# A change to a kernel

A Trainium2 kernel in Tile. Each change is traced through the code before it is run; then its result is given, and at the end why.

## The inputs

The reference program's inputs, by name, type and shape:

~~~text
x: float32 [2, 1024, 256]
cond_2048: float32 [2, 512]
itok_S_0_1023: int32 [1024]
cond_1024: float32 [2, 256]
mask_BxSx1_fk1: float32 [2, 1024, 1]
mask_BxS_ff1: float32 [2, 1024]
L0_cond_ln_w: float32 [256]
L0_cond_ln_b: float32 [256]
L0_cond_Wq: float32 [256, 256]
L0_cond_bq: float32 [256]
L0_cond_Wk: float32 [256, 256]
L0_cond_bk: float32 [256]
L0_cond_Wv: float32 [256, 256]
L0_cond_bv: float32 [256]
L0_cond_W_emb: float32 [512, 512]
L0_cond_b_emb: float32 [512]
L0_cond_ln2_w: float32 [256]
L0_cond_ln2_b: float32 [256]
L0_cond_W_out: float32 [256, 256]
L0_cond_b_out: float32 [256]
L1_cond_W_ada: float32 [512, 768]
L1_cond_b_ada: float32 [768]
L1_cond_gamma: float32 [256]
L1_cond_beta: float32 [256]
L1_cond_W_in: float32 [256, 1024]
L1_cond_conv_w: float32 [512, 1, 4]
L1_cond_conv_b: float32 [512]
L1_cond_W_xp: float32 [512, 96]
L1_cond_W_dt: float32 [64, 512]
L1_cond_b_dt: float32 [512]
L1_cond_A_log: float32 [512, 16]
L1_cond_D_param: float32 [512]
L1_cond_W_out: float32 [512, 256]
L2_cond_norm1_g: float32 [256]
L2_cond_norm1_b: float32 [256]
L2_cond_norm2_g: float32 [256]
L2_cond_norm2_b: float32 [256]
L2_cond_Wx: float32 [512, 256]
L2_cond_bx: float32 [512]
L2_cond_Wz: float32 [512, 256]
L2_cond_bz: float32 [512]
L2_cond_Wf: float32 [256, 512]
L2_cond_bf: float32 [256]
L2_cond_Wada: float32 [768, 512]
L2_cond_bada: float32 [768]
L2_cond_Wc1: float32 [512, 512]
L2_cond_bc1: float32 [512]
L2_cond_Wc2: float32 [512, 512]
L2_cond_bc2: float32 [512]
L2_cond_Wdbc1: float32 [96, 512]
L2_cond_Wdt1: float32 [512, 64]
L2_cond_bdt1: float32 [512]
L2_cond_Alog1: float32 [512, 16]
L2_cond_Dp1: float32 [512]
L2_cond_Wdbc2: float32 [96, 512]
L2_cond_Wdt2: float32 [512, 64]
L2_cond_bdt2: float32 [512]
L2_cond_Alog2: float32 [512, 16]
L2_cond_Dp2: float32 [512]
L3_cond_norm_w: float32 [256]
L3_cond_norm_b: float32 [256]
L3_cond_q_w: float32 [256, 256]
L3_cond_q_b: float32 [256]
L3_cond_k_w: float32 [256, 256]
L3_cond_k_b: float32 [256]
L3_cond_v_w: float32 [256, 256]
L3_cond_v_b: float32 [256]
L3_cond_emb_w: float32 [512, 512]
L3_cond_emb_b: float32 [512]
L3_cond_sb_norm_w: float32 [256]
L3_cond_sb_norm_b: float32 [256]
L3_cond_out_w: float32 [256, 256]
L3_cond_out_b: float32 [256]
~~~

## The kernel

This version passes the check below.

~~~python
from contextlib import ExitStack
import numpy as np
import concourse.bass as bass
import concourse.tile as tile
from concourse import mybir
from concourse._compat import with_exitstack
from concourse.masks import make_identity
F32 = mybir.dt.float32
I32 = mybir.dt.int32
AF = mybir.ActivationFunctionType
ALU = mybir.AluOpType
AX = mybir.AxisListType
PSUM = bass.MemoryType.PSUM
DRAM = bass.MemoryType.DRAM
P = 128
B, T, D = 2, 1024, 256
NB = T // P
E = 512
NM = E // P
NS = 16
R = 64
TH = 512
HD0 = 32
NG = 4
HD3 = 16
EPS = 1e-5
def _vec(v):
    return np.asarray(v).reshape(-1, P).T
def _mat(w):
    w = np.asarray(w)
    return w.reshape(-1, P, w.shape[1]).transpose(1, 0, 2)
def _per_channel(w):
    w = np.asarray(w).reshape(E, -1)
    return w.reshape(NM, P, -1).transpose(1, 0, 2).reshape(P, -1)
def _flat(*parts):
    return np.concatenate([np.asarray(p).reshape(P, -1) for p in parts], axis=1)
def _tall(w):
    w = np.asarray(w)
    return np.concatenate([w, np.zeros((P - w.shape[0], w.shape[1]), w.dtype)], axis=0)
def _interleave_bc(w):
    w = np.asarray(w)
    bc = w[:, R:].reshape(w.shape[0], 2, NS).transpose(0, 2, 1).reshape(w.shape[0], 2 * NS)
    return np.concatenate([w[:, :R], bc], axis=1)
def _pad_heads(w, at=None):
    w = np.asarray(w)
    w = w.reshape(-1, D // HD3, HD3)
    out = np.zeros((w.shape[0], D // HD3, 32), w.dtype)
    out[:, :, :HD3] = w
    if at is not None:
        out[:, :, HD3 + at] = 1.0
    return out.reshape(w.shape[0], -1)
def _columns(a):
    parts = {
        "ln_w": _vec(a["L0_cond_ln_w"]),
        "ln_b": _vec(a["L0_cond_ln_b"]),
        "bk": _vec(a["L0_cond_bk"]),
        "b_emb": _vec(a["L0_cond_b_emb"]),
        "ln2_w": _vec(a["L0_cond_ln2_w"]),
        "ln2_b": _vec(a["L0_cond_ln2_b"]),
        "b_ada1": _vec(a["L1_cond_b_ada"]),
        "gamma": _vec(a["L1_cond_gamma"]),
        "beta": _vec(a["L1_cond_beta"]),
        "conv_w": _per_channel(a["L1_cond_conv_w"]),
        "conv_b": _vec(a["L1_cond_conv_b"]),
        "bdt_0": _vec(a["L1_cond_b_dt"]),
        "D_0": _vec(a["L1_cond_D_param"]),
        "bz": _vec(a["L2_cond_bz"]),
        "bx": _vec(a["L2_cond_bx"]),
        "norm2_g": _vec(a["L2_cond_norm2_g"]),
        "norm2_b": _vec(a["L2_cond_norm2_b"]),
        "bc1": _vec(a["L2_cond_bc1"]),
        "bc2": _vec(a["L2_cond_bc2"]),
        "bdt_1": _vec(a["L2_cond_bdt1"]),
        "bdt_2": _vec(a["L2_cond_bdt2"]),
        "D_1": _vec(a["L2_cond_Dp1"]),
        "D_2": _vec(a["L2_cond_Dp2"]),
        "norm_w": _vec(a["L3_cond_norm_w"]),
        "norm_b": _vec(a["L3_cond_norm_b"]),
        "q_b": _vec(_pad_heads(np.asarray(a["L3_cond_q_b"])[None], 1)),
        "k_b": _vec(_pad_heads(np.asarray(a["L3_cond_k_b"])[None], 0)),
        "emb_b": _vec(a["L3_cond_emb_b"]),
        "sb_w": _vec(a["L3_cond_sb_norm_w"]),
        "sb_b": _vec(a["L3_cond_sb_norm_b"]),
        "A_0": _per_channel(a["L1_cond_A_log"]),
        "A_1": _per_channel(a["L2_cond_Alog1"]),
        "A_2": _per_channel(a["L2_cond_Alog2"]),
    }
    offs, n = {}, 0
    for k, v in parts.items():
        offs[k] = n
        n += v.shape[1]
    return offs, np.concatenate(list(parts.values()), axis=1)
def _layout(a):
    offs, cols = _columns(a)
    cond = np.asarray(a["cond_2048"])
    masks = [
        np.asarray(a["mask_BxSx1_fk1"]).reshape(B, T),
        np.asarray(a["mask_BxS_ff1"]).reshape(B, T),
    ]
    g = lambda name: np.asarray(a[name])
    arrays = {
        "x": g("x"),
        "idx": g("itok_S_0_1023").reshape(NB, P).T,
        "cond": cond.reshape(B, E // P, P).transpose(2, 1, 0),
        "cols": cols,
        "mask_rows": np.stack(masks),
        "mask_cols": np.concatenate([m.reshape(B * NB, P).T for m in masks], axis=1),
        "rows": np.concatenate(
            [
                g("L0_cond_bq"), g("L0_cond_bv"), g("L0_cond_b_out"),
                g("L1_cond_b_ada")[2 * D :],
                g("L2_cond_norm1_g"), g("L2_cond_norm1_b"), g("L2_cond_bada"), g("L2_cond_bf"),
                g("L3_cond_v_b"), g("L3_cond_out_b"),
            ]
        ),
        "w0": _flat(*(_mat(a[f"L0_cond_{n}"]) for n in ("Wq", "Wk", "Wv", "W_out"))),
        "w1a": _flat(_mat(a["L1_cond_W_in"])),
        "w1b": _flat(
            _mat(_interleave_bc(a["L1_cond_W_xp"])), _tall(a["L1_cond_W_dt"]), _mat(a["L1_cond_W_out"])
        ),
        "w2a": _flat(_mat(g("L2_cond_Wz").T), _mat(g("L2_cond_Wx").T)),
        "w2b": _flat(_mat(g("L2_cond_Wc1").T)),
        "w2c": _flat(_mat(g("L2_cond_Wc2").T)),
        "w2d": _flat(
            _mat(_interleave_bc(g("L2_cond_Wdbc1").T)), _mat(_interleave_bc(g("L2_cond_Wdbc2").T)),
            _tall(g("L2_cond_Wdt1").T), _tall(g("L2_cond_Wdt2").T), _mat(g("L2_cond_Wf").T),
        ),
        "w3a": _flat(_mat(_pad_heads(a["L3_cond_q_w"])), _mat(_pad_heads(a["L3_cond_k_w"]))),
        "w3b": _flat(_mat(a["L3_cond_v_w"]), _mat(a["L3_cond_out_w"])),
        "we0": _flat(_mat(a["L0_cond_W_emb"])),
        "we1": _flat(_mat(a["L1_cond_W_ada"])),
        "we2": _flat(_mat(g("L2_cond_Wada").T)),
        "we3": _flat(_mat(a["L3_cond_emb_w"])),
    }
    return offs, {k: np.ascontiguousarray(v) for k, v in arrays.items()}
@with_exitstack
def blocks_kernel(ctx: ExitStack, tc: tile.TileContext, d: dict, out: bass.AP, offs: dict):
    nc = tc.nc
    keep = ctx.enter_context(tc.tile_pool(name="keep", bufs=1))
    small = ctx.enter_context(tc.tile_pool(name="small", bufs=2))
    dram = ctx.enter_context(tc.tile_pool(name="scratch", bufs=2, space=DRAM))
    x_sb = keep.tile([P, B * NB, D], F32, name="x_sb")
    for b in range(B):
        for h in range(2):
            k0 = b * NB + h * (NB // 2)
            nc.sync.dma_start(
                x_sb[:, k0 : k0 + NB // 2, :],
                d["x"][b, h * TH : (h + 1) * TH, :].rearrange("(k p) d -> p k d", p=P),
            )
    cols = keep.tile([P, d["cols"].shape[1]], F32, name="cols")
    nc.scalar.dma_start(cols, d["cols"])
    cond = keep.tile([P, E // P, B], F32, name="cond")
    nc.scalar.dma_start(cond, d["cond"])
    mcols = keep.tile([P, 2 * B * NB], F32, name="mcols")
    nc.scalar.dma_start(mcols, d["mask_cols"])
    idx = keep.tile([P, NB], I32, name="idx")
    nc.scalar.dma_start(idx, d["idx"])
    ident = keep.tile([P, P], F32, name="ident")
    make_identity(nc, ident)
    def col(name, i=0, n=1):
        return cols[:, offs[name] + i : offs[name] + i + n]
    def load(name, tag, queue=None):
        t = wpool.tile([P, d[name].shape[1]], F32, name=name, tag=tag, bufs=4 if tag == "w8" else 1)
        (queue or nc.sync).dma_start(t, d[name])
        return t
    def bias_rows(pool, at, n, name):
        t = pool.tile([P, n * D], F32, name=name, bufs=1)
        nc.scalar.dma_start(t, d["rows"][at * D : (at + n) * D].partition_broadcast(P))
        return t
    def view(t, at, kb, n):
        return t[:, at : at + kb * n].rearrange("p (k n) -> p k n", n=n)
    a_neg = keep.tile([P, 3, NM, NS], F32, name="a_neg")
    a_flat = a_neg.rearrange("p a m n -> p (a m n)")
    nc.scalar.activation(a_flat, col("A_0", 0, 3 * NM * NS), AF.Exp)
    nc.vector.tensor_scalar(a_flat, a_flat, -1.0, None, ALU.mult)
    def layernorm(dst, src, nb):
        mv = small.tile([P, nb, 2], F32, name="mv")
        for k in range(nb):
            st = small.tile([P, 6], F32, name="st", bufs=4)
            nc.vector.bn_stats(st, src[:, k, :])
            nc.vector.bn_aggr(mv[:, k, :], st)
        rstd = small.tile([P, nb], F32, name="rstd")
        nc.vector.tensor_scalar(rstd, mv[:, :, 1], EPS, None, ALU.add)
        nc.scalar.activation(rstd, rstd, AF.Sqrt)
        nc.vector.reciprocal(rstd, rstd)
        for k in range(nb):
            nc.vector.tensor_scalar(
                dst[:, k, :], src[:, k, :], mv[:, k, 0:1], rstd[:, k : k + 1], ALU.subtract, ALU.mult
            )
    def to_features(src, evac):
        for kb in range(2):
            for h in range(2):
                ps = mm.tile([P, TH], F32, name="ps")
                for i in range(4):
                    nc.tensor.transpose(
                        ps[:, i * P : (i + 1) * P], src[:, h * 4 + i, kb * P : (kb + 1) * P], ident
                    )
                evac(kb, h, ps)
    def half(h):
        return slice(h * TH, (h + 1) * TH)
    def affine(dst, w, b):
        def evac(kb, h, ps):
            nc.scalar.activation(dst[:, kb, half(h)], ps, AF.Identity, bias=b(kb), scale=w(kb))
        return evac
    def linear_f(w, m0, nm, src, kbs, evac, rows=P):
        for m in range(nm):
            for h in range(2):
                ps = mm.tile([P, TH], F32, name="ps")
                for kb in range(kbs):
                    nc.tensor.matmul(
                        ps[:rows, :],
                        lhsT=w[:, kb, m0 + m * rows : m0 + (m + 1) * rows],
                        rhs=src[:, kb, half(h)],
                        start=kb == 0,
                        stop=kb == kbs - 1,
                    )
                evac(m, h, ps[:rows, :])
    def linear_t(w, src, kbs, evac):
        for k in range(0, NB, 2):
            ps = mm.tile([P, TH], F32, name="ps")
            for j in range(2):
                for kb in range(kbs):
                    nc.tensor.matmul(
                        ps[:, j * D : (j + 1) * D],
                        lhsT=src[:, kb, (k + j) * P : (k + j + 1) * P],
                        rhs=w[:, kb, :],
                        start=kb == 0,
                        stop=kb == kbs - 1,
                    )
            evac(k, ps.rearrange("p (j n) -> p j n", j=2))
    def over(row, n):
        return row.unsqueeze(1).to_broadcast([P, n, D])
    def add_residual(b, bias):
        def evac(k, ps):
            t = work.tile([P, 2, D], F32, name="res", bufs=3)
            nc.vector.tensor_tensor(t, ps, over(bias, 2), ALU.add)
            xs = x_sb[:, b * NB + k : b * NB + k + 2, :]
            nc.gpsimd.tensor_tensor(xs, xs, t, ALU.add)
        return evac
    def add_gated(b, gate, src_of):
        def evac(k, ps):
            t = work.tile([P, 2, D], F32, name="res", bufs=3)
            nc.vector.tensor_tensor(t, src_of(k, ps), over(gate, 2), ALU.mult)
            xs = x_sb[:, b * NB + k : b * NB + k + 2, :]
            nc.gpsimd.tensor_tensor(xs, xs, t, ALU.add)
        return evac
    sc = keep.tile([P, E // P, B], F32, name="sc")
    nc.scalar.activation(sc, cond, AF.Silu)
    mods = {
        n: (keep.tile([P, 2, B], F32, name=f"mod_w{n}"), keep.tile([P, 2, B], F32, name=f"mod_b{n}"))
        for n in (0, 1, 3)
    }
    gate1 = keep.tile([P, B, D], F32, name="gate1")
    gate2 = keep.tile([P, B, D], F32, name="gate2")
    w1m = keep.tile([P, B, D], F32, name="w1m")
    b1m = keep.tile([P, B, D], F32, name="b1m")
    def conditioning(pool):
        scb = pool.tile([P, E // P, B, P], F32, name="scb")
        nc.vector.tensor_copy(scb, sc.unsqueeze(3).to_broadcast([P, E // P, B, P]))
        we = {}
        for n in (0, 1, 2, 3):
            t = pool.tile([P, d[f"we{n}"].shape[1]], F32, name=f"we{n}")
            nc.sync.dma_start(t, d[f"we{n}"])
            we[n] = t.rearrange("p (k n) -> p k n", k=E // P)
        r1 = bias_rows(pool, 3, 1, "r1")
        r2 = bias_rows(pool, 4, 5, "r2")
        def as_columns(n, bias, scale_at, shift_at, w, b):
            ps = mm.tile([P, TH], F32, name="ps")
            for m in range(4):
                for kb in range(E // P):
                    nc.tensor.matmul(
                        ps[:, m * B : (m + 1) * B],
                        lhsT=we[n][:, kb, m * P : (m + 1) * P],
                        rhs=sc[:, kb, :],
                        start=kb == 0,
                        stop=kb == E // P - 1,
                    )
            e = small.tile([P, 4, B], F32, name="e")
            nc.vector.tensor_tensor(
                e,
                ps[:, : 4 * B].rearrange("p (m b) -> p m b", b=B),
                col(bias, 0, 4).unsqueeze(2).to_broadcast([P, 4, B]),
                ALU.add,
            )
            scale, shift = e[:, scale_at : scale_at + 2, :], e[:, shift_at : shift_at + 2, :]
            wm, bm = mods[n]
            cb = lambda name: col(name, 0, 2).unsqueeze(2).to_broadcast([P, 2, B])
            nc.vector.scalar_tensor_tensor(wm, scale, 1.0, cb(w), ALU.add, ALU.mult)
            nc.vector.scalar_tensor_tensor(bm, scale, 1.0, cb(b), ALU.add, ALU.mult)
            nc.vector.tensor_tensor(bm, bm, shift, ALU.add)
        def as_rows(n, b, at, width):
            ps = mm.tile([P, TH], F32, name="ps")
            for kb in range(E // P):
                nc.tensor.matmul(
                    ps[:, :width],
                    lhsT=scb[:, kb, b, :],
                    rhs=we[n][:, kb, at : at + width],
                    start=kb == 0,
                    stop=kb == E // P - 1,
                )
            return ps[:, :width]
        as_columns(0, "b_emb", 0, 2, "ln2_w", "ln2_b")
        as_columns(1, "b_ada1", 2, 0, "gamma", "beta")
        as_columns(3, "emb_b", 0, 2, "sb_w", "sb_b")
        for b in range(B):
            nc.vector.tensor_tensor(gate1[:, b, :], as_rows(1, b, 2 * D, D), r1, ALU.add)
            nc.vector.tensor_tensor(gate2[:, b, :], as_rows(2, b, 2 * D, D), r2[:, 4 * D :], ALU.add)
            ss = pool.tile([P, 2, D], F32, name="ss")
            nc.vector.tensor_tensor(
                ss.rearrange("p a d -> p (a d)"), as_rows(2, b, 0, 2 * D), r2[:, 2 * D : 4 * D], ALU.add
            )
            nc.vector.scalar_tensor_tensor(
                w1m[:, b, :], ss[:, 1, :], 1.0, r2[:, 0:D], ALU.add, ALU.mult
            )
            nc.vector.scalar_tensor_tensor(
                b1m[:, b, :], ss[:, 1, :], 1.0, r2[:, D : 2 * D], ALU.add, ALU.mult
            )
            nc.vector.tensor_tensor(b1m[:, b, :], b1m[:, b, :], ss[:, 0, :], ALU.add)
    def modulated_out(b, y, n, w, bias):
        layernorm(y, y, NB)
        wm, bm = mods[n]
        hT = work.tile([P, 2, T], F32, name="hT", tag="t8")
        def evac(kb, h, ps):
            nc.scalar.activation(
                hT[:, kb, half(h)], ps, AF.Silu, bias=bm[:, kb, b : b + 1], scale=wm[:, kb, b : b + 1]
            )
        to_features(y, evac)
        linear_t(w, hT, 2, add_residual(b, bias))
    def layer0(b):
        xb = x_sb[:, b * NB : (b + 1) * NB, :]
        t8 = lambda name, shape: work.tile(shape, F32, name=name, tag="t8")
        xn = t8("xn", [P, NB, D])
        layernorm(xn, xb, NB)
        xT = t8("xT", [P, 2, T])
        to_features(xn, affine(xT, lambda kb: col("ln_w", kb), lambda kb: col("ln_b", kb)))
        mrow = work.tile([P, T], F32, name="mrow", bufs=2)
        nc.scalar.dma_start(mrow, d["mask_rows"][0, b, :].partition_broadcast(P))
        nc.gpsimd.tensor_scalar(mrow, mrow, -1.0, 1.0, ALU.mult, ALU.add)
        nc.gpsimd.tensor_scalar(mrow, mrow, -1e6, None, ALU.mult)
        kT = t8("kT", [P, 2, T])
        def evac_k(m, h, ps):
            nc.vector.scalar_tensor_tensor(
                kT[:, m, half(h)], ps, col("bk", m), mrow[:, half(h)], ALU.add, ALU.add
            )
        linear_f(wk, 0, 2, xT, 2, evac_k)
        ksum = small.tile([P, 2], F32, name="ksum")
        for m in range(2):
            kmax = small.tile([P, 1], F32, name="kmax")
            nc.vector.tensor_reduce(kmax, kT[:, m, :], AX.X, ALU.max, negate=True)
            nc.scalar.activation(
                kT[:, m, :], kT[:, m, :], AF.Exp, bias=kmax, accum_out=ksum[:, m : m + 1]
            )
        nc.vector.reciprocal(ksum, ksum)
        k = t8("k", [P, NB, D])
        for t in range(0, NB, 2):
            ps = mm.tile([P, TH], F32, name="ps")
            for j in range(2):
                for m in range(2):
                    at = j * D + m * P
                    nc.tensor.transpose(
                        ps[:, at : at + P], kT[:, m, (t + j) * P : (t + j + 1) * P], ident
                    )
            nc.scalar.copy(k[:, t : t + 2, :], ps.rearrange("p (j n) -> p j n", j=2))
        v = t8("v", [P, NB, D])
        def evac_v(t, ps):
            nc.vector.tensor_tensor(v[:, t : t + 2, :], ps, over(bv, 2), ALU.add)
            for j in range(2):
                c = b * NB + t + j
                nc.vector.tensor_scalar(
                    v[:, t + j, :], v[:, t + j, :], mcols[:, c : c + 1], None, ALU.mult
                )
        linear_t(wv, xT, 2, evac_v)
        q = t8("q", [P, NB, D])
        linear_t(
            wq, xT, 2,
            lambda t, ps: nc.vector.tensor_tensor(q[:, t : t + 2, :], ps, over(bq, 2), ALU.add),
        )
        nh = NB * D // HD0
        qh = q.rearrange("p k (h e) -> p (k h) e", e=HD0)
        qmax = small.tile([P, nh], F32, name="qmax")
        nc.vector.tensor_reduce(qmax, qh, AX.X, ALU.max)
        nc.vector.tensor_tensor(qh, qh, qmax.unsqueeze(2).to_broadcast([P, nh, HD0]), ALU.subtract)
        nc.scalar.activation(q, q, AF.Exp)
        qsum = small.tile([P, nh], F32, name="qsum")
        nc.vector.tensor_reduce(qsum, qh, AX.X, ALU.add)
        nc.vector.reciprocal(qsum, qsum)
        nc.gpsimd.tensor_tensor(qh, qh, qsum.unsqueeze(2).to_broadcast([P, nh, HD0]), ALU.mult)
        qT = t8("qT", [P, 2, T])
        to_features(q, lambda kb, h, ps: nc.scalar.copy(qT[:, kb, half(h)], ps))
        att = work.tile([P, 2, P], F32, name="att", bufs=2)
        nc.vector.memset(att, 0.0)
        for m in range(2):
            ps = mm.tile([P, TH], F32, name="ps")
            for t in range(NB):
                nc.tensor.matmul(
                    ps[:, :P],
                    lhsT=k[:, t, m * P : (m + 1) * P],
                    rhs=v[:, t, m * P : (m + 1) * P],
                    start=t == 0,
                    stop=t == NB - 1,
                )
            for j in range(P // HD0):
                s = slice(j * HD0, (j + 1) * HD0)
                nc.vector.tensor_scalar(att[s, m, s], ps[s, s], ksum[s, m : m + 1], None, ALU.mult)
        y = t8("y", [P, NB, D])
        for t in range(0, NB, 2):
            ps = mm.tile([P, TH], F32, name="ps")
            for j in range(2):
                for m in range(2):
                    at = j * D + m * P
                    nc.tensor.matmul(
                        ps[:, at : at + P],
                        lhsT=qT[:, m, (t + j) * P : (t + j + 1) * P],
                        rhs=att[:, m, :],
                        start=True,
                        stop=True,
                    )
            nc.scalar.copy(y[:, t : t + 2, :], ps.rearrange("p (j n) -> p j n", j=2))
        modulated_out(b, y, 0, wo, bo)
    def ssm(n, u, w_dbc, w_dt, finish):
        dbc = work.tile([R + 2 * NS, T], F32, name="dbc", bufs=1)
        linear_f(
            w_dbc, 0, 1, u, NM,
            lambda m, h, ps: nc.scalar.copy(dbc[:, half(h)], ps),
            rows=R + 2 * NS,
        )
        bc_d = dram.tile([2 * NS, T], F32, name="bc_d")
        nc.sync.dma_start(bc_d, dbc[R:, :])
        dt = work.tile([P, NM, T], F32, name="dt", tag="big")
        dtu = work.tile([P, NM, T], F32, name="dtu", tag="big")
        for pair in range(0, NM, 2):
            ex = work.tile([P, 2, T], F32, name="ex", tag="t8")
            for i in range(2):
                m = pair + i
                for h in range(2):
                    ps = mm.tile([P, TH], F32, name="ps")
                    nc.tensor.matmul(
                        ps, lhsT=w_dt[:R, m * P : (m + 1) * P], rhs=dbc[:R, half(h)], start=True, stop=True
                    )
                    nc.scalar.activation(ex[:, i, half(h)], ps, AF.Abs, bias=col(f"bdt_{n}", m))
                    nc.vector.tensor_scalar(
                        dt[:, m, half(h)], ps, col(f"bdt_{n}", m), 0.0, ALU.add, ALU.max
                    )
            lg = dtu[:, pair : pair + 2, :]
            nc.scalar.activation(ex, ex, AF.Exp, scale=-1.0)
            nc.scalar.activation(lg, ex, AF.Ln, bias=1.0)
            for i in range(2):
                m = pair + i
                lost = work.tile([P, T], F32, name="lost", tag="t4")
                nc.vector.tensor_scalar(lost, ex[:, i, :], 1.0, 1.0, ALU.add, ALU.subtract)
                nc.gpsimd.tensor_tensor(lost, ex[:, i, :], lost, ALU.subtract)
                nc.gpsimd.tensor_tensor(lost, lg[:, i, :], lost, ALU.add)
                nc.vector.tensor_tensor(dt[:, m, :], dt[:, m, :], lost, ALU.add)
                nc.gpsimd.tensor_tensor(dtu[:, m, :], dt[:, m, :], u[:, m, :], ALU.mult)
        last = small.tile([P, NS, NM], F32, name="last")
        for h in range(2):
            ys = [accp.tile([P, TH], F32, name="acc") for _ in range(NM)]
            for s in range(NS):
                if s % 2 == 0:
                    bc = work.tile([P, 4, TH], F32, name="bc", bufs=2)
                    nc.sync.dma_start(bc, bc_d[2 * s : 2 * s + 4, half(h)].partition_broadcast(P))
                for m in range(NM):
                    da = work.tile([P, TH], F32, name="da", bufs=3)
                    nc.scalar.activation(
                        da, dt[:, m, half(h)], AF.Exp, scale=a_neg[:, n, m, s : s + 1]
                    )
                    st = work.tile([P, TH], F32, name="state", bufs=4)
                    nc.gpsimd.tensor_tensor(st, dtu[:, m, half(h)], bc[:, 2 * (s % 2), :], ALU.mult)
                    nc.vector.tensor_tensor_scan(
                        st, da, st, 0.0 if h == 0 else last[:, s, m : m + 1], ALU.mult, ALU.add
                    )
                    if h == 0:
                        nc.scalar.copy(last[:, s, m : m + 1], st[:, TH - 1 : TH])
                    nc.vector.tensor_tensor(st, st, bc[:, 2 * (s % 2) + 1, :], ALU.mult)
                    nc.tensor.matmul(ys[m], lhsT=ident, rhs=st, start=s == 0, stop=s == NS - 1)
            for m in range(NM):
                finish(m, h, ys[m])
    def layer1(b, xd):
        xg = work.tile([P, NB, D], F32, name="xg", tag="t8")
        for k in range(NB):
            gather(xg[:, k, :], xd, k)
        layernorm(xg, xg, NB)
        hT = work.tile([P, 2, T], F32, name="hT", tag="t8")
        wm, bm = mods[1]
        to_features(
            xg, affine(hT, lambda kb: wm[:, kb, b : b + 1], lambda kb: bm[:, kb, b : b + 1])
        )
        w_in = view(w1a, 0, 2, 2 * E)
        xm = work.tile([P, NM, T], F32, name="xm", tag="big")
        sz = work.tile([P, NM, T], F32, name="sz", tag="big")
        raw = {}
        def evac_x(m, h, ps):
            if h == 0:
                raw[m] = work.tile([P, 3 + T], F32, name="raw", tag="t4")
                nc.vector.memset(raw[m][:, :3], 0.0)
            nc.scalar.copy(raw[m][:, 3 + h * TH : 3 + (h + 1) * TH], ps)
            if h == 0:
                return
            cw = lambda k: col("conv_w", 4 * m + k)
            acc = work.tile([P, T], F32, name="conv", tag="t4")
            nc.vector.tensor_scalar(acc, raw[m][:, 3:], cw(3), col("conv_b", m), ALU.mult, ALU.add)
            for k in range(3):
                nc.vector.scalar_tensor_tensor(
                    acc, raw[m][:, k : k + T], cw(k), acc, ALU.mult, ALU.add
                )
            nc.scalar.activation(xm[:, m, :], acc, AF.Silu)
        linear_f(w_in, 0, NM, hT, 2, evac_x)
        linear_f(
            w_in, E, NM, hT, 2,
            lambda m, h, ps: nc.scalar.activation(sz[:, m, half(h)], ps, AF.Silu),
        )
        nx = NM * (R + 2 * NS)
        def finish(m, h, ps):
            o = xm[:, m, half(h)]
            nc.vector.scalar_tensor_tensor(o, o, col("D_0", m), ps, ALU.mult, ALU.add)
            nc.vector.tensor_tensor(o, o, sz[:, m, half(h)], ALU.mult)
        ssm(0, xm, view(w1b, 0, NM, R + 2 * NS), w1b[:, nx : nx + E], finish)
        y = work.tile([P, NB, D], F32, name="y1", tag="t8")
        yd = dram.tile([T, D], F32, name="yd")
        def evac_y(k, ps):
            nc.scalar.copy(y[:, k : k + 2, :], ps)
        linear_t(view(w1b, nx + E, NM, D), xm, NM, evac_y)
        nc.sync.dma_start(yd.rearrange("(k p) d -> p k d", p=P), y)
        yg = work.tile([P, NB, D], F32, name="yg", tag="t8")
        for k in range(NB):
            gather(yg[:, k, :], yd, k)
        evac = add_gated(b, gate1[:, b, :], lambda k, _: yg[:, k : k + 2, :])
        for k in range(0, NB, 2):
            evac(k, None)
    def gather(dst, src, k):
        nc.gpsimd.indirect_dma_start(
            out=dst,
            out_offset=None,
            in_=src,
            in_offset=bass.IndirectOffsetOnAxis(ap=idx[:, k : k + 1], axis=0),
            bounds_check=T - 1,
            oob_is_err=False,
        )
    def layer2(b):
        xb = x_sb[:, b * NB : (b + 1) * NB, :]
        skip = work.tile([P, NB, D], F32, name="skip", tag="t8")
        layernorm(skip, xb, NB)
        nc.gpsimd.tensor_tensor(skip, skip, over(w1m[:, b, :], NB), ALU.mult)
        nc.vector.tensor_tensor(skip, skip, over(b1m[:, b, :], NB), ALU.add)
        evac = add_gated(b, gate2[:, b, :], lambda _, t: t)
        for k in range(0, NB, 2):
            t = work.tile([P, 2, D], F32, name="sb", tag="res", bufs=3)
            nc.gpsimd.tensor_tensor(t, skip[:, k : k + 2, :], over(bf, 2), ALU.add)
            evac(k, t)
        layernorm(skip, skip, NB)
        xT = work.tile([P, 2, T], F32, name="xT", tag="t8")
        to_features(skip, affine(xT, lambda kb: col("norm2_g", kb), lambda kb: col("norm2_b", kb)))
        mz = work.tile([P, NM, T], F32, name="mz", tag="big")
        linear_f(
            view(w2a, 0, 2, E), 0, NM, xT, 2,
            lambda m, h, ps: nc.vector.tensor_scalar(
                mz[:, m, half(h)], ps, col("bz", m), None, ALU.add
            ),
        )
        z1 = work.tile([P, NM, T], F32, name="z1", tag="big")
        z2 = work.tile([P, NM, T], F32, name="z2", tag="big")
        linear_f(
            view(w2b, 0, NM, E), 0, NM, mz, NM,
            lambda m, h, ps: nc.scalar.activation(
                z1[:, m, half(h)], ps, AF.Identity, bias=col("bc1", m)
            ),
        )
        linear_f(
            view(w2c, 0, NM, E), 0, NM, mz, NM,
            lambda m, h, ps: nc.vector.tensor_scalar(
                z2[:, m, half(1 - h)][:, ::-1], ps, col("bc2", m), None, ALU.add
            ),
        )
        nx, at = NM * (R + 2 * NS), 2 * NM * (R + 2 * NS)
        def finish_of(z, n):
            def finish(m, h, ps):
                o = z[:, m, half(h)]
                nc.vector.scalar_tensor_tensor(o, o, col(f"D_{n}", m), ps, ALU.mult, ALU.add)
            return finish
        ssm(1, z1, view(w2d, 0, NM, R + 2 * NS), w2d[:, at : at + E], finish_of(z1, 1))
        ssm(2, z2, view(w2d, nx, NM, R + 2 * NS), w2d[:, at + E : at + 2 * E], finish_of(z2, 2))
        def evac_x(m, h, ps):
            act = work.tile([P, TH], F32, name="act", tag="da", bufs=3)
            nc.scalar.activation(act, ps, AF.Silu, bias=col("bx", m))
            o = z1[:, m, half(h)]
            nc.vector.tensor_tensor(o, o, z2[:, m, half(1 - h)][:, ::-1], ALU.add)
            nc.gpsimd.tensor_tensor(o, o, act, ALU.mult)
        linear_f(view(w2a, 2 * E, 2, E), 0, NM, xT, 2, evac_x)
        linear_t(
            view(w2d, at + 2 * E, NM, D), z1, NM, add_gated(b, gate2[:, b, :], lambda _, ps: ps)
        )
    def attention_inputs(b):
        xb = x_sb[:, b * NB : (b + 1) * NB, :]
        xn = work.tile([P, NB, D], F32, name="xn", tag="t8")
        layernorm(xn, xb, NB)
        xT = work.tile([P, 2, T], F32, name="xT", tag="t8")
        to_features(xn, affine(xT, lambda kb: col("norm_w", kb), lambda kb: col("norm_b", kb)))
        mrow = work.tile([1, T], F32, name="mrow3", bufs=1)
        nc.scalar.dma_start(mrow, d["mask_rows"][1, b : b + 1, :])
        nc.vector.tensor_scalar(mrow, mrow, -1.0, 1.0, ALU.mult, ALU.add)
        nc.vector.tensor_scalar(mrow, mrow, -1e6, None, ALU.mult)
        mrow_d = dram.tile([1, T], F32, name="mrow_d")
        nc.sync.dma_start(mrow_d, mrow)
        def queries_and_keys(g):
            q = work.tile([P, T], F32, name="q3", bufs=3)
            k = work.tile([P, T], F32, name="k3", bufs=3)
            linear_f(
                view(w3a, 2 * E, 2, E), g * P, 1, xT, 2,
                lambda m, h, ps: nc.scalar.activation(
                    k[:, half(h)], ps, AF.Identity, bias=col("k_b", g)
                ),
            )
            for j in range(4):
                r = 32 * j + HD3 + 1
                nc.sync.dma_start(k[r : r + 1, :], mrow_d)
            linear_f(
                view(w3a, 0, 2, E), g * P, 1, xT, 2,
                lambda m, h, ps: nc.vector.tensor_scalar(
                    q[:, half(h)], ps, col("q_b", g), None, ALU.add
                ),
            )
            return q, k
        vp = vps[b]
        def evac_v(t, ps):
            tmp = work.tile([P, 2, D], F32, name="res", bufs=3)
            nc.vector.tensor_tensor(tmp, ps, over(bv3, 2), ALU.add)
            for j in range(2):
                c = (B + b) * NB + t + j
                nc.gpsimd.tensor_scalar(
                    vp[:, t + j, :, :HD3],
                    tmp[:, j, :].rearrange("p (h e) -> p h e", e=HD3),
                    mcols[:, c : c + 1], None, ALU.mult,
                )
        linear_t(view(w3b, 0, 2, D), xT, 2, evac_v)
        y = work.tile([P, NB, D], F32, name="y3", bufs=2)
        return queries_and_keys, vp, y
    def maxima(q, k, negm, half_max):
        for t in range(NB):
            for h in range(2):
                for jp in range(2):
                    s = scp.tile([P, 2, TH], F32, name="s")
                    for i in range(2):
                        r = slice(64 * jp + 32 * i, 64 * jp + 32 * i + 32)
                        nc.tensor.matmul(
                            s[:, i, :], lhsT=q[r, t * P : (t + 1) * P], rhs=k[r, half(h)],
                            start=True, stop=True,
                        )
                    nc.vector.tensor_reduce(
                        half_max[:, h, t, 2 * jp : 2 * jp + 2], s, AX.X, ALU.max, negate=True
                    )
                    yield
        nc.vector.tensor_tensor(
            negm[:, :, :, HD3], half_max[:, 0, :, :], half_max[:, 1, :, :], ALU.min
        )
        for h in range(2):
            ps = mm.tile([P, TH], F32, name="ps")
            for i in range(4):
                nc.tensor.transpose(
                    ps[:, i * P : (i + 1) * P],
                    negm[:, 4 * h + i, :, :].rearrange("p a e -> p (a e)"),
                    ident,
                )
            nc.vector.tensor_tensor(q[:, half(h)], q[:, half(h)], ps, ALU.add)
    def weighted(q, k, vp, y, g):
        for h in range(2):
            av = accp.tile([P, TH], F32, name="av")
            for t in range(NB):
                ps = []
                for jp in (1, 0):
                    s = scp.tile([P, 2, TH], F32, name="s")
                    for i in range(2):
                        r = slice(64 * jp + 32 * i, 64 * jp + 32 * i + 32)
                        nc.tensor.matmul(
                            s[:, i, :], lhsT=k[r, t * P : (t + 1) * P], rhs=q[r, half(h)],
                            start=True, stop=True,
                        )
                    p = work.tile([P, 2, TH], F32, name="p", bufs=6)
                    nc.scalar.activation(p, s, AF.Exp)
                    ps.insert(0, p)
                    if jp == 1:
                        yield
                for j in range(4):
                    nc.tensor.matmul(
                        av[32 * j : 32 * j + 32, :], lhsT=vp[:, t, 4 * g + j, :],
                        rhs=ps[j // 2][:, j % 2, :], start=t == 0, stop=t == NB - 1,
                    )
                yield
            avs = work.tile([P, TH], F32, name="avs", bufs=2)
            nc.vector.tensor_copy(avs, av)
            ps = mm.tile([P, TH], F32, name="ps")
            for i in range(4):
                nc.tensor.transpose(ps[:, i * P : (i + 1) * P], avs[:, i * P : (i + 1) * P], ident)
            pv = ps.rearrange("p (t j e) -> p t j e", j=4, e=32)
            rs = small.tile([P, 4, 4], F32, name="rs")
            nc.vector.reciprocal(rs, pv[:, :, :, HD3])
            for i in range(4):
                nc.vector.tensor_tensor(
                    y[:, 4 * h + i, 64 * g : 64 * (g + 1)].rearrange("p (j e) -> p j e", e=HD3),
                    pv[:, i, :, :HD3],
                    rs[:, i, :].unsqueeze(2).to_broadcast([P, 4, HD3]),
                    ALU.mult,
                )
    def together(*steps):
        steps = list(steps)
        while steps:
            steps = [s for s in steps if next(s, steps) is not steps]
    def layer3(negms, half_maxs):
        parts = [attention_inputs(b) for b in range(B)]
        groups = [(b, g) for b in range(B) for g in range(NG)]
        def first_pass(n):
            b, g = groups[n]
            qk.append(parts[b][0](g))
            return maxima(*qk[n], negms[n % 2], half_maxs[n % 2])
        qk = []
        together(first_pass(0))
        for n, (b, g) in enumerate(groups):
            steps = [first_pass(n + 1)] if n + 1 < len(groups) else []
            together(*steps, weighted(*qk[n], *parts[b][1:], g))
            if g == NG - 1:
                modulated_out(b, parts[b][2], 3, view(w3b, 2 * D, 2, D), bo3)
                nc.sync.dma_start(
                    out[b].rearrange("(k p) d -> p k d", p=P), x_sb[:, b * NB : (b + 1) * NB, :]
                )
    with ExitStack() as first:
        wpool = first.enter_context(tc.tile_pool(name="weights", bufs=1))
        w0 = load("w0", "w8")
        wq, wk, wv, wo = (view(w0, i * 2 * D, 2, D) for i in range(4))
        w1a = load("w1a", "w8")
        w1b = load("w1b", "w8")
        mm = first.enter_context(tc.tile_pool(name="mm", bufs=4, space=PSUM))
        accp = first.enter_context(tc.tile_pool(name="acc", bufs=4, space=PSUM))
        xds = []
        with tc.tile_pool(name="setup", bufs=1) as setup, tc.tile_pool(name="work0", bufs=8) as work:
            r0 = bias_rows(work, 0, 3, "r0")
            bq, bv, bo = (r0[:, i * D : (i + 1) * D] for i in range(3))
            conditioning(setup)
            for b in range(B):
                layer0(b)
                xd = dram.tile([T, D], F32, name="xd")
                nc.sync.dma_start(
                    xd.rearrange("(k p) d -> p k d", p=P), x_sb[:, b * NB : (b + 1) * NB, :]
                )
                xds.append(xd)
        w2a = load("w2a", "w8")
        w2d = load("w2d", "w11")
        w2b = load("w2b", "w8")
        with tc.tile_pool(name="work1", bufs=2) as t8p:
            work = _Tags(t8p, {"t8": 2, "t4": 3, "big": 4})
            for b in range(B):
                layer1(b, xds[b])
            bf = bias_rows(t8p, 9, 1, "bf")
            w2c = load("w2c", "w8")
            for b in range(B):
                layer2(b)
    with ExitStack() as last_layer:
        accp = last_layer.enter_context(tc.tile_pool(name="av3", bufs=2, space=PSUM))
        scp = last_layer.enter_context(tc.tile_pool(name="s3", bufs=3, space=PSUM))
        mm = _Banks(scp)
        t8p = last_layer.enter_context(tc.tile_pool(name="work3", bufs=1))
        work = _Tags(t8p, {"t8": 4})
        wpool = t8p
        w3a = load("w3a", "w3a")
        w3b = load("w3b", "w3b")
        r3 = bias_rows(t8p, 10, 2, "r3")
        bv3, bo3 = r3[:, :D], r3[:, D:]
        vps, negms, half_maxs = [], [], []
        for i in range(2):
            t = t8p.tile([P, NB, D // HD3, 32], F32, name=f"vp{i}")
            nc.gpsimd.memset(t, 0.0)
            nc.gpsimd.memset(t[:, :, :, HD3 : HD3 + 1], 1.0)
            vps.append(t)
            t = t8p.tile([P, NB, 4, 32], F32, name=f"negm{i}")
            nc.gpsimd.memset(t, 0.0)
            negms.append(t)
            half_maxs.append(t8p.tile([P, 2, NB, 4], F32, name=f"half_max{i}"))
        layer3(negms, half_maxs)
class _Banks:
    def __init__(self, pool):
        self.pool = pool
    def tile(self, shape, dtype, *, name):
        return self.pool.tile([P, 2, TH], dtype, name="s")[:, 0, :]
class _Tags:
    def __init__(self, pool, bufs):
        self.pool, self.bufs = pool, bufs
    def tile(self, shape, dtype, *, name, tag="", bufs=None):
        return self.pool.tile(shape, dtype, name=name, tag=tag, bufs=bufs or self.bufs.get(tag))
def kernel(**inputs):
    import concourse.bacc as bacc
    from concourse.bass_utils import run_bass_kernel_spmd as run
    offs, arrays = _layout(inputs)
    nc = bacc.Bacc("TRN2", target_bir_lowering=False, num_devices=1)
    drams = {
        k: nc.dram_tensor(f"in_{k}", v.shape, mybir.dt.from_np(v.dtype), kind="ExternalInput").ap()
        for k, v in arrays.items()
    }
    out = nc.dram_tensor("out_x", (B, T, D), F32, kind="ExternalOutput").ap()
    with tile.TileContext(nc) as tc:
        blocks_kernel(tc, drams, out, offs)
    r = run(nc, [{f"in_{k}": v for k, v in arrays.items()}], core_ids=[0])
    return r.results[0]["out_x"]
~~~

## The check

Each version is built for the chip and then run in the instruction-level simulator with its race detector on. The run must end, and the outputs must be finite and agree with the reference within bounds. A version can fail by a data race, a semaphore race, a deadlock, NaN or inf, wrong values, a read of memory that it has not written, or a refusal by the build. The simulator fills memory that was never written with NaN and refuses most reads of bytes that still belong to an earlier tile. Tile gives a tile its slot at its first write; tiles of one tag take their slots in the order in which the code first writes them, while other ready work may be reordered; a deadlock over slots is found when the kernel is built.

## Change 1, to the kernel above

~~~diff
--- before.py
+++ after.py
@@ -10,6 +10,8 @@
 AF = mybir.ActivationFunctionType
 ALU = mybir.AluOpType
 AX = mybir.AxisListType
+PE, ACT = mybir.EngineType.PE, mybir.EngineType.Activation
+DVE, POOL = mybir.EngineType.DVE, mybir.EngineType.Pool
 PSUM = bass.MemoryType.PSUM
 DRAM = bass.MemoryType.DRAM
 P = 128
@@ -37,10 +39,6 @@
 def _tall(w):
     w = np.asarray(w)
     return np.concatenate([w, np.zeros((P - w.shape[0], w.shape[1]), w.dtype)], axis=0)
-def _interleave_bc(w):
-    w = np.asarray(w)
-    bc = w[:, R:].reshape(w.shape[0], 2, NS).transpose(0, 2, 1).reshape(w.shape[0], 2 * NS)
-    return np.concatenate([w[:, :R], bc], axis=1)
 def _pad_heads(w, at=None):
     w = np.asarray(w)
     w = w.reshape(-1, D // HD3, HD3)
@@ -116,13 +114,13 @@
         "w0": _flat(*(_mat(a[f"L0_cond_{n}"]) for n in ("Wq", "Wk", "Wv", "W_out"))),
         "w1a": _flat(_mat(a["L1_cond_W_in"])),
         "w1b": _flat(
-            _mat(_interleave_bc(a["L1_cond_W_xp"])), _tall(a["L1_cond_W_dt"]), _mat(a["L1_cond_W_out"])
+            _mat(a["L1_cond_W_xp"]), _tall(a["L1_cond_W_dt"]), _mat(a["L1_cond_W_out"])
         ),
         "w2a": _flat(_mat(g("L2_cond_Wz").T), _mat(g("L2_cond_Wx").T)),
         "w2b": _flat(_mat(g("L2_cond_Wc1").T)),
         "w2c": _flat(_mat(g("L2_cond_Wc2").T)),
         "w2d": _flat(
-            _mat(_interleave_bc(g("L2_cond_Wdbc1").T)), _mat(_interleave_bc(g("L2_cond_Wdbc2").T)),
+            _mat(g("L2_cond_Wdbc1").T), _mat(g("L2_cond_Wdbc2").T),
             _tall(g("L2_cond_Wdt1").T), _tall(g("L2_cond_Wdt2").T), _mat(g("L2_cond_Wf").T),
         ),
         "w3a": _flat(_mat(_pad_heads(a["L3_cond_q_w"])), _mat(_pad_heads(a["L3_cond_k_w"]))),
@@ -160,7 +158,7 @@
     def col(name, i=0, n=1):
         return cols[:, offs[name] + i : offs[name] + i + n]
     def load(name, tag, queue=None):
-        t = wpool.tile([P, d[name].shape[1]], F32, name=name, tag=tag, bufs=4 if tag == "w8" else 1)
+        t = wpool.tile([P, d[name].shape[1]], F32, name=name, tag=tag, bufs=3 if tag == "w8" else 1)
         (queue or nc.sync).dma_start(t, d[name])
         return t
     def bias_rows(pool, at, n, name):
@@ -232,14 +230,14 @@
         return row.unsqueeze(1).to_broadcast([P, n, D])
     def add_residual(b, bias):
         def evac(k, ps):
-            t = work.tile([P, 2, D], F32, name="res", bufs=3)
+            t = work.tile([P, 2, D], F32, name="res", bufs=2)
             nc.vector.tensor_tensor(t, ps, over(bias, 2), ALU.add)
             xs = x_sb[:, b * NB + k : b * NB + k + 2, :]
             nc.gpsimd.tensor_tensor(xs, xs, t, ALU.add)
         return evac
     def add_gated(b, gate, src_of):
         def evac(k, ps):
-            t = work.tile([P, 2, D], F32, name="res", bufs=3)
+            t = work.tile([P, 2, D], F32, name="res", bufs=2)
             nc.vector.tensor_tensor(t, src_of(k, ps), over(gate, 2), ALU.mult)
             xs = x_sb[:, b * NB + k : b * NB + k + 2, :]
             nc.gpsimd.tensor_tensor(xs, xs, t, ALU.add)
@@ -418,16 +416,25 @@
             nc.scalar.copy(y[:, t : t + 2, :], ps.rearrange("p (j n) -> p j n", j=2))
         modulated_out(b, y, 0, wo, bo)
     def ssm(n, u, w_dbc, w_dt, finish):
-        dbc = work.tile([R + 2 * NS, T], F32, name="dbc", bufs=1)
+        dbc = work.tile([R + 2 * NS, T], F32, name="dbc", tag="t4")
         linear_f(
             w_dbc, 0, 1, u, NM,
             lambda m, h, ps: nc.scalar.copy(dbc[:, half(h)], ps),
             rows=R + 2 * NS,
         )
-        bc_d = dram.tile([2 * NS, T], F32, name="bc_d")
-        nc.sync.dma_start(bc_d, dbc[R:, :])
+        c_d = dram.tile([NS, T], F32, name="c_d")
+        nc.sync.dma_start(c_d, dbc[R + NS :, :])
+        bT = work.tile([P, NB, 2 * NS], F32, name="bT", bufs=1)
+        ps = mm.tile([P, TH], F32, name="ps")
+        for i in range(NB):
+            nc.tensor.transpose(
+                ps[:, i * 2 * NS : (i + 1) * 2 * NS],
+                dbc[R:, i * P : (i + 1) * P],
+                ident[R : R + 2 * NS, R : R + 2 * NS],
+            )
+        nc.scalar.copy(bT.rearrange("p i n -> p (i n)"), ps[:, : NB * 2 * NS])
         dt = work.tile([P, NM, T], F32, name="dt", tag="big")
-        dtu = work.tile([P, NM, T], F32, name="dtu", tag="big")
+        dtuT = work.tile([P, NB, E], F32, name="dtuT", tag="big")
         for pair in range(0, NM, 2):
             ex = work.tile([P, 2, T], F32, name="ex", tag="t8")
             for i in range(2):
@@ -441,40 +448,91 @@
                     nc.vector.tensor_scalar(
                         dt[:, m, half(h)], ps, col(f"bdt_{n}", m), 0.0, ALU.add, ALU.max
                     )
-            lg = dtu[:, pair : pair + 2, :]
             nc.scalar.activation(ex, ex, AF.Exp, scale=-1.0)
-            nc.scalar.activation(lg, ex, AF.Ln, bias=1.0)
+            losts = []
             for i in range(2):
-                m = pair + i
                 lost = work.tile([P, T], F32, name="lost", tag="t4")
                 nc.vector.tensor_scalar(lost, ex[:, i, :], 1.0, 1.0, ALU.add, ALU.subtract)
                 nc.gpsimd.tensor_tensor(lost, ex[:, i, :], lost, ALU.subtract)
-                nc.gpsimd.tensor_tensor(lost, lg[:, i, :], lost, ALU.add)
+                losts.append(lost)
+            nc.scalar.activation(ex, ex, AF.Ln, bias=1.0)
+            for i in range(2):
+                m, lost = pair + i, losts[i]
+                nc.gpsimd.tensor_tensor(lost, ex[:, i, :], lost, ALU.add)
                 nc.vector.tensor_tensor(dt[:, m, :], dt[:, m, :], lost, ALU.add)
-                nc.gpsimd.tensor_tensor(dtu[:, m, :], dt[:, m, :], u[:, m, :], ALU.mult)
-        last = small.tile([P, NS, NM], F32, name="last")
-        for h in range(2):
-            ys = [accp.tile([P, TH], F32, name="acc") for _ in range(NM)]
-            for s in range(NS):
-                if s % 2 == 0:
-                    bc = work.tile([P, 4, TH], F32, name="bc", bufs=2)
-                    nc.sync.dma_start(bc, bc_d[2 * s : 2 * s + 4, half(h)].partition_broadcast(P))
-                for m in range(NM):
-                    da = work.tile([P, TH], F32, name="da", bufs=3)
-                    nc.scalar.activation(
-                        da, dt[:, m, half(h)], AF.Exp, scale=a_neg[:, n, m, s : s + 1]
-                    )
-                    st = work.tile([P, TH], F32, name="state", bufs=4)
-                    nc.gpsimd.tensor_tensor(st, dtu[:, m, half(h)], bc[:, 2 * (s % 2), :], ALU.mult)
-                    nc.vector.tensor_tensor_scan(
-                        st, da, st, 0.0 if h == 0 else last[:, s, m : m + 1], ALU.mult, ALU.add
-                    )
-                    if h == 0:
-                        nc.scalar.copy(last[:, s, m : m + 1], st[:, TH - 1 : TH])
-                    nc.vector.tensor_tensor(st, st, bc[:, 2 * (s % 2) + 1, :], ALU.mult)
-                    nc.tensor.matmul(ys[m], lhsT=ident, rhs=st, start=s == 0, stop=s == NS - 1)
-            for m in range(NM):
-                finish(m, h, ys[m])
+                nc.gpsimd.tensor_tensor(lost, dt[:, m, :], u[:, m, :], ALU.mult)
+                for h in range(2):
+                    ps = mm.tile([P, TH], F32, name="ps")
+                    for k in range(4):
+                        at = (4 * h + k) * P
+                        nc.tensor.transpose(ps[:, k * P : (k + 1) * P], lost[:, at : at + P], ident)
+                    nc.scalar.copy(
+                        dtuT[:, 4 * h : 4 * h + 4, m * P : (m + 1) * P],
+                        ps.rearrange("p (k e) -> p k e", k=4),
+                    )
+        last = small.tile([P, NS, NM], F32, name="last", bufs=1)
+        slots = [(h, s, m) for h in range(2) for s in range(NS) for m in range(NM)]
+        bxT, cb, da, bx, st, hc, ys = {}, {}, {}, {}, {}, {}, {}
+        def scaled(h, s, m):
+            t = bxT[h, s, m] = work.tile([P, E], F32, name="bxT", bufs=7)
+            nc.scalar.activation(
+                t, dtuT[:, 4 * h + m, :], AF.Identity, scale=bT[:, 4 * h + m, s : s + 1]
+            )
+            if m == 0:
+                cb[h, s] = work.tile([P, TH], F32, name="cb", bufs=3)
+                nc.sync.dma_start(cb[h, s], c_d[s, half(h)].partition_broadcast(P))
+        def decay(h, s, m):
+            t = da[h, s, m] = work.tile([P, TH], F32, name="da", bufs=3)
+            nc.scalar.activation(t, dt[:, m, half(h)], AF.Exp, scale=a_neg[:, n, m, s : s + 1])
+        def turned(h, s, m):
+            t = bx[h, s, m] = mm.tile([P, TH], F32, name="ps")
+            for i in range(4):
+                nc.tensor.transpose(
+                    t[:, i * P : (i + 1) * P], bxT[h, s, i][:, m * P : (m + 1) * P], ident
+                )
+        def scan(h, s, m):
+            if m % 2 == 0:
+                st[h, s, m] = work.tile([P, 2, TH], F32, name="state", bufs=3)
+                st[h, s, m + 1] = st[h, s, m]
+            t = st[h, s, m]
+            nc.vector.tensor_tensor_scan(
+                t[:, m % 2, :], da.pop((h, s, m)), bx.pop((h, s, m)),
+                0.0 if h == 0 else last[:, s, m : m + 1], ALU.mult, ALU.add,
+            )
+            if h == 0 and m % 2 == 1:
+                nc.vector.tensor_copy(last[:, s, m - 1 : m + 1], t[:, :, TH - 1])
+        def weighted_state(h, s, m):
+            t = hc[h, s, m] = work.tile([P, TH], F32, name="hc", bufs=3)
+            nc.gpsimd.tensor_tensor(t, st[h, s, m][:, m % 2, :], cb[h, s], ALU.mult)
+        def summed(h, s, m):
+            if s == 0 and m == 0:
+                ys[h] = [accp.tile([P, TH], F32, name="acc") for _ in range(4)]
+            for i in range(4):
+                nc.tensor.matmul(
+                    ys[h][i][:, m * P : (m + 1) * P], lhsT=hc[h, s, m][:, i * P : (i + 1) * P],
+                    rhs=ident, is_transpose=True, start=s == 0 and m == 0,
+                    stop=s == NS - 1 and m == NM - 1,
+                )
+            if s == NS - 1 and m == NM - 1:
+                yT = work.tile([P, 4, E], F32, name="yT", tag="t8")
+                for i in range(4):
+                    if i % 2:
+                        nc.scalar.copy(yT[:, i, :], ys[h][i])
+                    else:
+                        nc.vector.tensor_copy(yT[:, i, :], ys[h][i])
+                for j in range(NM):
+                    ps = mm.tile([P, TH], F32, name="ps")
+                    for i in range(4):
+                        nc.tensor.transpose(
+                            ps[:, i * P : (i + 1) * P], yT[:, i, j * P : (j + 1) * P], ident
+                        )
+                    finish(j, h, ps)
+        stages = [(scaled, 6), (decay, 2), (turned, 2), (scan, 0), (weighted_state, 0), (summed, -2)]
+        with tc.manual_schedule(engines={PE, ACT, DVE, POOL}):
+            for at in range(-6, len(slots) + 2):
+                for stage, ahead in stages:
+                    if 0 <= at + ahead < len(slots):
+                        stage(*slots[at + ahead])
     def layer1(b, xd):
         xg = work.tile([P, NB, D], F32, name="xg", tag="t8")
         for k in range(NB):
@@ -544,7 +602,7 @@
         nc.vector.tensor_tensor(skip, skip, over(b1m[:, b, :], NB), ALU.add)
         evac = add_gated(b, gate2[:, b, :], lambda _, t: t)
         for k in range(0, NB, 2):
-            t = work.tile([P, 2, D], F32, name="sb", tag="res", bufs=3)
+            t = work.tile([P, 2, D], F32, name="sb", tag="res", bufs=2)
             nc.gpsimd.tensor_tensor(t, skip[:, k : k + 2, :], over(bf, 2), ALU.add)
             evac(k, t)
         layernorm(skip, skip, NB)
@@ -622,7 +680,7 @@
             return q, k
         vp = vps[b]
         def evac_v(t, ps):
-            tmp = work.tile([P, 2, D], F32, name="res", bufs=3)
+            tmp = work.tile([P, 2, D], F32, name="res", bufs=2)
             nc.vector.tensor_tensor(tmp, ps, over(bv3, 2), ALU.add)
             for j in range(2):
                 c = (B + b) * NB + t + j
~~~

### Trace

1. Hunks in order.
- Engine aliases `PE, ACT, DVE, POOL` are added.
- `_interleave_bc` goes, and `w1b` and `w2d` keep plain B then C columns.
- `load`: tag `w8` has 3 slots instead of 4.
- `res` (and `sb`, tag `res`) has 2 slots instead of 3.
- `ssm` front: `dbc` moves to tag `t4`, DRAM `bc_d` becomes `c_d` [16, T], and `bT` [128, 8, 32] is new, made through one `mm` bank.
- `dtu` becomes `dtuT` (tag `big`, time on partitions). Ln runs in place in `ex`.
- The scan loop becomes six staged functions with tags `bxT` 7, `cb` 3, `da` 3, `state` 3, `hc` 3, `yT` (tag `t8`), banks `ps` 4 and `acc` 4, under `tc.manual_schedule`.

2. Column order. The removed helper turned `[B | C]` into pairs, read as `bc[:, 2 * (s % 2), :]` for B and `+ 1` for C. Without it dbc rows 64..79 are B and 80..95 are C. `c_d` takes `dbc[R + NS :, :]`, 16 rows of C. `bT` takes rows 64..95, and `scaled` reads columns s = 0..15, which are B. Both uses agree, and the weight widths stay 96.

3. `bT` transposes. Input `dbc[64:96, 128 cols]`, identity `ident[64:96, 64:96]`: both start at partition 64 with 32 rows. The output is [128, 32], eight of them filling 256 of 512 columns, and the copy reads exactly `NB * 2 * NS` = 256. Each transpose starts its own group, so cleared bits cost nothing, as nothing there accumulates.

4. Softplus in place. `lost` = (ex+1)-1 and then ex-lost, both for i = 0 and 1, are traced before `nc.scalar.activation(ex, ex, AF.Ln, bias=1.0)`. Afterwards `lost` gains ln, dt gains `lost`, and `lost` is reused for dt*u. The dependency tracking holds Ln behind those reads. Four transposes per half fill `dtuT[:, 4h:4h+4, m*128...]`; m = 0..3 and h = 0, 1 cover all 8 × 512 elements.

5. Tags outside the loop. `t4`: dbc plus two `lost` tiles makes 3 live. Is a fourth wanted while dbc lives? Pair 1's first `lost` reuses pair 0's, whose readers need no later `t4` tile, so no. `big`: xm, sz, dt, dtuT, or z1, z2, dt, dtuT, is 4 of 4. `t8` in layer2: xT is held over both `ssm` calls, leaving one slot for ex, ex, yT, yT in turn. Each finishes before the next is written. `res`: `sb` and the gated `t` are two live tiles, and the next `sb` needs only the DVE multiply to be done.

6. `w8` at three slots. After layer0, w2a takes w0's slot. `w2b = load("w2b", "w8")` now needs w1a's release, which comes in layer1(1), although it is traced before layer1. Would it block the sync queue ahead of `c_d` and `cb` loads? SP is not in the manual set, and a load without a slot is not ready while other ready work may pass it. w2c follows and takes w1b's slot. Layer1 reads neither, so no circle forms.

7. Space during work1, bytes per partition. keep: 16384 + 1216 (300 columns, rounded) + 32 + 128 + 32 + 512 + 768 + 32 + 192 + 8192 = 27488. small: about 1920. weights: 3×8192 + 11264 = 35840. work1: t8 16384, t4 3×4128 = 12384, big 65536, bf 1024, bT 1024, bxT 14336, cb 6144, da 6144, state 12288, hc 6144, res 4096 = 145504. Total 210752, against about 208 KiB = 212992 usable by the Trainium skill's page on SBUF. About 2.2 KB remains. PSUM is 4 + 4 banks.

8. Data flow in the loop. `scaled(h,s,m)` uses m as a time block: `dtuT[:, 4h+m, :]` times `bT[:, 4h+m, s]`. `turned(h,s,m)` gathers the four time blocks of channel block m into [channel, time]. Slot 0 is turned at at = -2, when `scaled` has reached slot 4, so blocks 0..3 exist. Slot 64 (h=1) is turned at 62, with 64..68 scaled. The last, 127, is turned at 125; 127 was scaled at 121. All names are written before use.

9. `bxT` with 7 slots. `scaled(7)` is traced at at = 1 and needs tile 0's slot, but tile 0's last reader `turned(3)` is traced later in that same trip. A circle? ACT waits for PE. `turned(3)` needs bxT 0..3, already issued, and a `ps` slot; slots 0..2 hold at most three of four. PE ahead of it has `turned(2)`; `summed` has not begun. In steady state `turned(4q+3)` needs `scan(4q-1)`, which needs `decay(4q-1)`, issued on ACT four trips before `scaled(4q+7)`. With orders fixed per engine this clears. A single global order would stick here; `engines={PE, ACT, DVE, POOL}` reads as per-engine, though the builder's handling is not printed.

10. Other slots. `decay(n)` needs `scan(n-3)`, one trip earlier. `weighted_state(n)` needs `summed(n-3)`, also one trip earlier. `scan(2p)` needs the state pair p-3, last read by `weighted_state(2p-5)`. For their slots, `cb` loads wait on earlier Pool reads.

11. End of h = 0, at = 65. `turned(66)` and `turned(67)` hold two banks, and scans 64 and 65 freed the others. The four `ps` of the finish loop: j = 0, 1 take those two, j = 2 needs `finish(0)`, which DVE reaches before `scan(66)`. Slots come from a free pool, so j = 2 need not wait for 66's bank. `scaled(71)` on ACT waits for `turned(67)`, earlier on PE than the finish. `ys[1]` is first written at at = 66, after the yT copies. No circle.

12. Scan and carries. `tensor_tensor_scan` reads da from SBUF and bx from PSUM, a single PSUM tensor input, as VectorE requires. `last[:, s, m-1:m+1]` is copied after odd m at h = 0 and read 64 slots later. Pool reads only `state` and `cb`, both SBUF.

13. Accumulating transposes. `is_transpose=True, start=s == 0 and m == 0`. The Trainium skill's PSUM page says first_mm clears the whole bank's bits: m = 0 clears, m = 1..3 at s = 0 find clear bits and overwrite, and s ≥ 1 adds. PE order is fixed, so m = 0 is first. Does a transpose add? The same page denies it for 1- and 2-byte elements and says an fp32 transpose sets the bit; these are fp32, so adding is the implied reading, not a stated one. Output is `hc.T` [time, channel], turned back by yT into [channel, time] for `finish`, matching the old `ys[m]`.

14. PSUM sharing. ACT copies odd `ys`, DVE even ones, each a separate bank, after the last `summed`. `finish` overwrites u, whose last read was in the dt*u step. Closed.

15. Weighing. No fault is established. The riskiest access is the accumulating fp32 transpose into `ys`, closed by the single `start=s == 0 and m == 0` with the bank-wide clear. Next is the seventh `bxT` slot, closed by per-engine order. Forecast: the version passes, with slot deadlock and a transpose that does not add as the leftover risks.

Verdict before the run: it passes the check (chance of passing: 67 in 100).

### Result

The version passed the check. It also gave the right result on a Trainium2 chip.

## Why change 1 passed

A near version deadlocked:

~~~text
DeadlockException: Deadlock detected!
Tile w2b_963 (needed by I-964, InstDMACopy from kernel.py::162) is waiting for a slot of tag 'w8' of pool 'weights' (bufs=3); all of that tag's slots are held by w1a_101, w1b_103, w2a_959.
Tile cb_2583 (needed by I-2584, InstDMACopy from kernel.py::483) is waiting for a slot of tag 'cb' (without tag= or offset=, a tile's tag is its name) of pool 'work1' (bufs=3); all of that tag's slots are held by cb_2336, cb_2406, cb_2511.
Tile yT_2476 (needed by I-2480, InstTensorCopy from kernel.py::520) is waiting for a slot of tag 'bxT' of pool 'work1' (bufs=7); all of that tag's slots are held by bxT_2404, bxT_2423, bxT_2440, bxT_2457, yT_2473, yT_2474, yT_2475.
[cut]
~~~

From that version to this one:

~~~diff
--- before.py
+++ after.py
@@ -515,15 +515,15 @@
                 )
             if s == NS - 1 and m == NM - 1:
-                yT = [work.tile([P, E], F32, name="yT", tag="bxT", bufs=7) for _ in range(4)]
+                yT = work.tile([P, 4, E], F32, name="yT", tag="t8")
                 for i in range(4):
                     if i % 2:
-                        nc.scalar.copy(yT[i], ys[h][i])
+                        nc.scalar.copy(yT[:, i, :], ys[h][i])
                     else:
-                        nc.vector.tensor_copy(yT[i], ys[h][i])
+                        nc.vector.tensor_copy(yT[:, i, :], ys[h][i])
                 for j in range(NM):
                     ps = mm.tile([P, TH], F32, name="ps")
                     for i in range(4):
                         nc.tensor.transpose(
-                            ps[:, i * P : (i + 1) * P], yT[i][:, j * P : (j + 1) * P], ident
+                            ps[:, i * P : (i + 1) * P], yT[:, i, j * P : (j + 1) * P], ident
                         )
                     finish(j, h, ps)
~~~

The place nearest to breaking is the end of h = 0. `summed` for slot 63 runs in trip at = 65, while `(scaled, 6)` has already reached slot 71. `turned` for slot 67 comes earlier in that trip and frees slots 64 to 67. The `bxT` tiles of slots 68 to 71 stay live until `turned(71)` in trip 69.

The near version put four `yT` tiles into tag `bxT` as well. That asks for 4 + 4 = 8 slots of 7. Its message agrees: `yT_2476` waits while four `bxT` tiles and `yT_2473`, `yT_2474` and `yT_2475` hold all seven slots. The four are likely slots 68 to 71; the message does not name slots. In the printed order the `yT` transposes stand ahead of `turned(71)`, so the tiles cannot be freed first. The waits on `w2b_963` and `cb_2583` are likely consequences.

This version writes `yT = work.tile([P, 4, E], F32, name="yT", tag="t8")`, one 8192-byte tile. Tag `t8` has two slots. In layer2 `xT` holds one, and the `ex` and `yT` tiles take the other in turn, each finished before the next. In layer1 `hT` is no longer read by then.

The deciding rule, that slots are handed out at first write and a circle is refused at the build, comes from the check's description; the counts come from the code and match the message.

The trace in hindsight. Steps 5 and 11 decided it: `yT` draws on `t8`, not on the seven `bxT` slots, and `scaled(71)` needs only `turned(67)`.

Step 12 is false in one number: `last` is "read 64 slots later". That holds for odd m. The column of an even m is copied at slot m + 1, so it is read 63 slots later; the order is still safe. Step 14 leaves out that `finish` itself reads `o`, the same part of `u`, in the instruction that overwrites it; that read is in place and harmless.

The result settles that per-engine order under `tc.manual_schedule` did not stick at `scaled(7)` (step 9, resting on unprinted builder code), that `w2b` did not block the `cb` loads for ever (step 6), and that the space fits (step 7). The chip's right result settles step 13's doubt here: the fp32 transposes into `ys` add. The single global order of step 9 is not run.

To carry over. When a software-pipelined loop under a manual per-engine schedule takes an extra tile from a rotating tag, count the tiles that the run-ahead stages still hold at that trip, plus the new ones, against the tag's bufs.
